# Rescheduling of the routing ranks, their counts and the closing step of each expert chunk

A Trainium2 kernel in raw Bass, reviewed for correctness before it was run.

## The reference

~~~python
import numpy as np
import jax
import jax.numpy as jnp
def _softmax(x, axis=-1):
    return jax.nn.softmax(x, axis=axis)
def _gelu(x):
    return jax.nn.gelu(x, approximate=True)
def _silu(x):
    return jax.nn.silu(x)
def _sigmoid(x):
    return jax.nn.sigmoid(x)
def _layernorm(x, axis=-1, eps=1e-05):
    m = jnp.mean(x, axis=axis, keepdims=True)
    v = jnp.var(x, axis=axis, keepdims=True)
    return (x - m) / jnp.sqrt(v + eps)
def _scatter_add(tgt, idx, src, axis=0):
    return tgt.at[idx].add(src)
def _segment_sum(src, seg, n):
    return jax.ops.segment_sum(src, seg, n)
kernel_name = 'mk_adj_ffn_d1_adj_r2_c822c0'
def setup_inputs(seed: int=0):
    np.random.seed(seed)
    _w = jnp.asarray
    def _rec_inputs():
        import jax
        import jax.numpy as jnp
        _gk = jax.random.key(seed)
        x = 7.22e-05 + 1 * jax.random.normal(jax.random.fold_in(_gk, 1), (128, 128, 128), jnp.float32)
        _a = jax.random.bernoulli(jax.random.fold_in(_gk, 2), 0.0625, (128, 128, 128))
        _a = jnp.logical_or(_a, jnp.swapaxes(_a, -1, -2))
        _a = jnp.logical_or(_a, jnp.eye(128, dtype=bool))
        _af = _a.astype(jnp.float32)
        _af = _af * jax.random.uniform(jax.random.fold_in(_gk, 3), (128, 128, 128), jnp.float32, 0.05, 1)
        adj = _af
        return (x, adj)
    x, adj = _rec_inputs()
    def _L0_gnn_setup():
        import jax, jax.numpy as jnp
        import numpy as np
        B, K, H = (32, 512, 128)
        LN_EPS = 1e-05
        def layer_norm(x, gamma, beta):
            mu = jnp.mean(x, axis=-1, keepdims=True)
            var = jnp.mean(jnp.square(x - mu), axis=-1, keepdims=True)
            return (x - mu) * jax.lax.rsqrt(var + LN_EPS) * gamma + beta
        key = jax.random.key(seed)
        k1, k2, k3, k4 = jax.random.split(key, 4)
        x = jax.random.normal(k1, (B, K, H), dtype=jnp.float32)
        adj = jax.random.uniform(k2, (B, K, K), dtype=jnp.float32)
        s = 1.0 / np.sqrt(H)
        W_rel = jax.random.normal(k3, (H, H), dtype=jnp.float32) * s
        b_rel = jnp.zeros((H,), dtype=jnp.float32)
        W_root = jax.random.normal(k4, (H, H), dtype=jnp.float32) * s
        ln_gamma = jnp.ones((H,), dtype=jnp.float32)
        ln_beta = jnp.zeros((H,), dtype=jnp.float32)
        return {'x': x, 'adj': adj, 'W_rel': W_rel, 'b_rel': b_rel, 'W_root': W_root, 'ln_gamma': ln_gamma, 'ln_beta': ln_beta}
    _L0_gnn_all = _L0_gnn_setup()
    _L0_gnn_in = {k: v for k, v in _L0_gnn_all.items() if k in ('W_rel', 'b_rel', 'W_root', 'ln_gamma', 'ln_beta')}
    del _L0_gnn_all
    def _L0_ffn_setup():
        import jax, jax.numpy as jnp
        import numpy as np
        B, S, D, E, H, K = (4, 2048, 128, 8, 256, 2)
        key = jax.random.key(seed)
        ks = jax.random.split(key, 6)
        x = jax.random.normal(ks[0], (B, S, D), jnp.float32)
        Wg = jax.random.normal(ks[1], (D, E), jnp.float32) * 0.02
        bg = jnp.zeros((E,), jnp.float32)
        W1 = jax.random.normal(ks[2], (E, D, H), jnp.float32) * 0.02
        b1 = jnp.zeros((E, H), jnp.float32)
        W2 = jax.random.normal(ks[3], (E, H, D), jnp.float32) * 0.02
        b2 = jnp.zeros((E, D), jnp.float32)
        return {'x': x, 'Wg': Wg, 'bg': bg, 'W1': W1, 'b1': b1, 'W2': W2, 'b2': b2}
    _L0_ffn_all = _L0_ffn_setup()
    _L0_ffn_in = {k: v for k, v in _L0_ffn_all.items() if k in ('Wg', 'bg', 'W1', 'b1', 'W2', 'b2')}
    del _L0_ffn_all
    return {'x': x, 'adj': adj, 'L0_gnn_W_rel': _L0_gnn_in['W_rel'], 'L0_gnn_b_rel': _L0_gnn_in['b_rel'], 'L0_gnn_W_root': _L0_gnn_in['W_root'], 'L0_gnn_ln_gamma': _L0_gnn_in['ln_gamma'], 'L0_gnn_ln_beta': _L0_gnn_in['ln_beta'], 'L0_ffn_Wg': _L0_ffn_in['Wg'], 'L0_ffn_bg': _L0_ffn_in['bg'], 'L0_ffn_W1': _L0_ffn_in['W1'], 'L0_ffn_b1': _L0_ffn_in['b1'], 'L0_ffn_W2': _L0_ffn_in['W2'], 'L0_ffn_b2': _L0_ffn_in['b2']}
def reference(x, adj, L0_gnn_W_rel, L0_gnn_b_rel, L0_gnn_W_root, L0_gnn_ln_gamma, L0_gnn_ln_beta, L0_ffn_Wg, L0_ffn_bg, L0_ffn_W1, L0_ffn_b1, L0_ffn_W2, L0_ffn_b2):
    import jax
    import jax.numpy as jnp
    def _L0_gnn_ref(x, adj, W_rel, b_rel, W_root, ln_gamma, ln_beta):
        import jax, jax.numpy as jnp
        import numpy as np
        B, K, H = (32, 512, 128)
        LN_EPS = 1e-05
        def layer_norm(x, gamma, beta):
            mu = jnp.mean(x, axis=-1, keepdims=True)
            var = jnp.mean(jnp.square(x - mu), axis=-1, keepdims=True)
            return (x - mu) * jax.lax.rsqrt(var + LN_EPS) * gamma + beta
        h = layer_norm(x, ln_gamma, ln_beta)
        agg = jnp.einsum('bij,bjh->bih', adj, h)
        conv = jnp.einsum('bkh,ho->bko', agg, W_rel) + b_rel + jnp.einsum('bkh,ho->bko', h, W_root)
        return x + jax.nn.relu(conv)
    def _L0_ffn_ref(x, Wg, bg, W1, b1, W2, b2):
        import jax, jax.numpy as jnp
        import numpy as np
        B, S, D, E, H, K = (4, 2048, 128, 8, 256, 2)
        Bv, Sv, Dv = x.shape
        gate_scores = x @ Wg + bg
        _, idx = jax.lax.top_k(gate_scores, K)
        mask = jax.nn.one_hot(idx, E, dtype=x.dtype).sum(axis=-2)
        xf = x.reshape(-1, Dv)
        mf = mask.reshape(-1, E)
        h = jax.nn.gelu(jnp.einsum('td,edh->teh', xf, W1) + b1[None], approximate=False)
        y = jnp.einsum('teh,ehd->ted', h, W2) + b2[None]
        out = jnp.einsum('ted,te->td', y, mf)
        return out.reshape(Bv, Sv, Dv)
    x = x + _L0_gnn_ref(_layernorm(x, axis=-1), adj, L0_gnn_W_rel, L0_gnn_b_rel, L0_gnn_W_root, L0_gnn_ln_gamma, L0_gnn_ln_beta)
    x = x + _L0_ffn_ref(_layernorm(x, axis=-1), L0_ffn_Wg, L0_ffn_bg, L0_ffn_W1, L0_ffn_b1, L0_ffn_W2, L0_ffn_b2)
    return x
_drawn_inputs = setup_inputs
def setup_inputs(seed=0):
    import zlib
    import numpy as np
    out = dict(_drawn_inputs(seed))
    spreads = {'L0_gnn_b_rel': (0.0, 0.299),
     'L0_gnn_ln_gamma': (1.0, 0.2),
     'L0_gnn_ln_beta': (0.0, 0.1),
     'L0_ffn_bg': (0.0, 0.1),
     'L0_ffn_b1': (0.0, 0.8),
     'L0_ffn_b2': (0.0, 0.1)}
    factors = {'L0_ffn_W1': 2.962}
    for name, (base, spread) in spreads.items():
        noise = np.random.default_rng([zlib.crc32(name.encode()), seed]).standard_normal(out[name].shape)
        drawn = base * np.exp(spread * noise) if base else spread * noise
        out[name] = jnp.asarray(drawn.astype(out[name].dtype))
    for name, factor in factors.items():
        out[name] = (out[name] * factor).astype(out[name].dtype)
    return out
~~~

## The kernel before

This version passed the check below.

Parts that the change does not touch are left out, as marked.

~~~python
from contextlib import ExitStack
import numpy as np
import concourse.bass as bass
from concourse import mybir
F32 = mybir.dt.float32
BF16 = mybir.dt.bfloat16
U32 = mybir.dt.uint32
I32 = mybir.dt.int32
ALU = mybir.AluOpType
ACT = mybir.ActivationFunctionType
AX = mybir.AxisListType
P = 128
GRAPHS = 128
TOKENS = GRAPHS * P
UB = 4
UNITS = GRAPHS // UB
A_DEEP = 8
A_LOOPS = UNITS // A_DEEP
LOADS = 4
DEEP = 4
E = 8
HID = 256
HT = HID // P
EPS = 1e-5
PAIRS = [(a, b) for a in range(E) for b in range(a + 1, E)]
NG = len(PAIRS)
C = 256
CJ = C // P
REGION = C + TOKENS
CHUNKS = (TOKENS - NG) // C + NG
CHUNKS += -CHUNKS % DEEP
CQUADS = CHUNKS // DEEP
ROW = 132
ID, MEAN, RSTD = P, P + 1, P + 2
PACK = HID + HT * P + HT
BIG = 1e38
T_IDENT = 0
T_TRI = T_IDENT + P
T_W = T_TRI + P
T_CODE = T_W + E
T_BASE = T_CODE + NG
T_VALS = T_BASE + NG
T_CHUNK = T_VALS + 5 * NG
T_ROW = T_CHUNK + 1
T_COLS = T_ROW + CJ
def constants():
# ... lines 47 to 60 left out
    return t, ids, pad
def back(k, q, d, deep):
    return (k, q - d) if q >= d else (k - 1, q - d + deep)
def exists(k, q, d, deep, n):
# ... lines 65 to 67 left out
def slot(k, q, d=0):
    return exists(k, q, d, A_DEEP, UNITS + 2)
def chunk(k, q, d=0):
    return exists(k, q, d, DEEP, CHUNKS)
def build(nc, x, adj, W_rel, b_rel, W_root, gamma, beta, Wg, bg, W1, b1, W2, b2, table, ids, pad, out):
    rows_dram = nc.dram_tensor("rows_by_group", [NG * REGION, ROW], F32, kind="Internal").ap()
    with ExitStack() as ctx:
        def sb(name, shape, dt=F32):
            return ctx.enter_context(nc.sbuf_tensor(name, shape, dt))
        def sem(name):
            return ctx.enter_context(nc.semaphore(name))
# ... lines 79 to 125 left out
        PB = 2 * UB
# ... lines 127 to 169 left out
        bank = [ctx.enter_context(nc.psum_tensor(f"bank{i}", [P, 512], F32)) for i in range(8)]
# ... lines 171 to 240 left out
        SMALL = 8
        block = ctx.enter_context(nc.Block())
        @block.sync
        def _(sp):
# ... lines 245 to 266 left out
            def load_rows(k, q):
                if chunk(k, q, DEEP):
                    sp.wait_ge(s_xb, DEEP * (k - 1) + q + 1)
                first = sp.value_load(chunk_tab[0:1, bass.ds(4 * (DEEP * k + q), 1)], min_val=0,
# ... lines 271 to 281 left out
        def _(pool):
# ... lines 283 to 289 left out
            def scatter(k, q):
                n, pair = A_DEEP * k + q, A_DEEP // 2 * k + q // 2
                if unit(k, q, A_DEEP):
                    pool.wait_ge(s_scat[q], 16 * UB * k)
# ... lines 294 to 297 left out
                pool.wait_ge(s_meta, n + 1)
                pool.wait_ge(s_pos, pair + 1)
                pool.sem_inc(s_turn_pool, 1)
                for b in range(UB):
# ... lines 302 to 321 left out
        def _(act):
# ... lines 323 to 387 left out
            def slots(k):
                for q in range(A_DEEP):
                    if unit(k, q):
                        transposed(k, q)
                    if unit(k, q, 2):
                        x1_transposed(*back(k, q, 2, A_DEEP))
                    if unit(k, q, 1):
                        roots(*back(k, q, 1, A_DEEP))
                        residual(*back(k, q, 1, A_DEEP))
                    if unit(k, q, 3):
                        row_stats(*back(k, q, 3, A_DEEP))
                    if slot(k, q):
                        stds(k, q)
            slots(0)
            with act.Fori(1, A_LOOPS) as k:
                slots(k)
            slots(A_LOOPS)
            def second_weights(k, q):
                n = DEEP * k + q
                if chunk(k, q, DEEP):
                    act.wait_ge(s_y, n + 1 - DEEP)
                e = act.value_load(chunk_tab[0:1, bass.ds(4 * n + 2, 1)], min_val=0, max_val=E - 1)
                act.activation(wbuf[:, q, 1], experts[:, bass.ds(e, 1)].rearrange("p o c -> p (o c)"), ACT.Copy)\
                    .then_inc(s_w2, 1)
            def chunk_xT(k, q):
                n, t = DEEP * k + q, q % 2
                act.wait_ge(s_psxs, n + 1)
                if chunk(k, q, 2):
                    act.wait_ge(s_h, n - 1)
                act.activation(xsT[:, t], ps_xs[t], ACT.Copy).then_inc(s_xsT, 1)
            def gelus(k, q):
                n, t = DEEP * k + q, q % 2
                act.wait_ge(s_w, n + 1)
                act.wait_ge(s_h, n + 1)
                if chunk(k, q, 2):
                    act.wait_ge(s_y, n - 1)
                for s in range(2):
                    for h in range(HT):
                        last = act.activation(gT[:, t, s, h], ps_h[t][s][:, h], ACT.Gelu,
                                              bias=wbuf[:, q, s, HID + HT * P + h:HID + HT * P + h + 1])
                last.then_inc(s_gel, 1)
            def chunk_slots(k):
                for q in range(DEEP):
                    second_weights(k, q)
                    chunk_xT(k, q)
                    if chunk(k, q, 1):
                        gelus(*back(k, q, 1, DEEP))
            act.wait_ge(s_tbm, 16)
            act.wait_ge(s_exp, 16 * (3 + 2 * HT))
            chunk_slots(0)
            with act.Fori(1, CQUADS) as k:
                chunk_slots(k)
            gelus(*back(CQUADS, 0, 1, DEEP))
        @block.vector
        def _(dve):
            dve.wait_ge(s_tab, 16)
            dve.wait_ge(s_ready, 6)
            dve.tensor_copy(tri[:, :], tab[:, T_TRI:T_TRI + P]).then_inc(s_setup, 1)
            dve.tensor_scalar(tri_rest[:, :], tab[:, T_TRI:T_TRI + P], -1.0, 1.0, ALU.mult, ALU.add)\
                .then_inc(s_setup, 1)
            dve.tensor_copy(base_row[:, :, :], tab[0:1, None, T_BASE:T_BASE + NG].to_broadcast([1, PB, NG]))\
                .then_inc(s_setup, 1)
            dve.tensor_scalar(center[:, :], ident, -1.0 / P, None, ALU.add).then_inc(s_setup, 1)
            dve.wait_ge(s_small, 16 * SMALL)
            dve.tensor_scalar(w_gam[:, :, :], w_in[:, :, :], gam[:, :], None, ALU.mult).then_inc(s_setup, 1)
            dve.tensor_copy(bet_mat[:, :], bet[:, :].to_broadcast([P, P])).then_inc(s_setup, 1)
            dve.wait_ge(s_fold, 1)
            dve.tensor_copy(w_cen[:, :, :], ps_w).then_inc(s_setup, 1)
            dve.tensor_copy(const_b[:, 0], ps_cb[:, 0]).then_inc(s_setup, 1)
            dve.tensor_tensor(const_b[:, 1], ps_cb[:, 1], brel_b[:, :], ALU.add).then_inc(s_setup, 1)
            dve.tensor_copy(wg[:, :], ps_wg).then_inc(s_setup, 1)
            dve.wait_ge(s_setup, 10)
            dve.tensor_copy(const_hml[:, 0], const_b[:, 1]).then_inc(s_setup, 1)
            dve.wait_ge(s_setup, 11)
            dve.tensor_tensor(part[:, :], const_b[:, 1], const_hml[:, 0], ALU.subtract).then_inc(s_setup, 1)
            dve.wait_ge(s_setup, 12)
            dve.tensor_copy(const_hml[:, 1], part[:, :]).then_inc(s_setup, 1)
            dve.wait_ge(s_setup, 13)
            dve.tensor_tensor(part[:, :], part[:, :], const_hml[:, 1], ALU.subtract).then_inc(s_setup, 1)
            dve.wait_ge(s_setup, 14)
            dve.tensor_copy(const_hml[:, 2], part[:, :]).then_inc(s_setup, 1)
            dve.wait_ge(s_setup, 15)
            dve.tensor_scalar(const_k[:, :], const_hml[:, 0], tab[:, T_IDENT:T_IDENT + 1], None, ALU.mult)\
                .then_inc(s_setup, 1)
            for i in range(1, 3):
                dve.wait_ge(s_setup, 15 + i)
                dve.scalar_tensor_tensor(const_k[:, :], const_hml[:, i], tab[:, T_IDENT + i:T_IDENT + i + 1],
                                         const_k[:, :], ALU.mult, ALU.add).then_inc(s_setup, 1)
            w_bc = tab[:, None, T_W:T_W + E].to_broadcast([P, PB, E])
            def x1(k, q):
                n, t = A_DEEP * k + q, q % 2
                dve.wait_ge(s_conv, n + 1)
                dve.wait_ge(s_xr, n + 1)
                if unit(k, q, A_DEEP):
                    dve.wait_ge(s_scat[q], 16 * UB * k)
                dve.scalar_tensor_tensor(row[:, q, :, 0:P], ps_c, 0.0, xr[:, t], ALU.max, ALU.add)\
                    .then_inc(s_x1, 1)
            def rstds(k, q):
                n, t = A_DEEP * k + q, q % 2
                dve.wait_ge(s_std, n + 1)
                dve.reciprocal(rstd[:, t], std[:, t]).then_inc(s_rstd, 1)
            def coefs(k, q):
                n, t = A_DEEP * k + q, q % 2
                dve.wait_ge(s_rstd, n + 1)
                dve.tensor_scalar(xr_scale[:, t], rstd[:, t, 0], 1.0, None, ALU.add)
                dve.scalar_tensor_tensor(xr_bias[:, t], mv[:, t, 0, :, 0], -1.0, rstd[:, t, 0], ALU.mult, ALU.mult)\
                    .then_inc(s_coef, 1)
            def product(k, q, b):
                n, t = A_DEEP * k + q, q % 2
                if b == 0:
                    dve.wait_ge(s_pspr, n + 1)
                    if unit(k, q, 2):
                        dve.wait_ge(s_conv, n - 1)
                last = dve.scalar_tensor_tensor(pr[:, t, b], ps_p[:, b], rstd[:, t, 2, b:b + 1],
                                                const_b[:, 0], ALU.mult, ALU.add)
                if b == UB - 1:
                    last.then_inc(s_pr, 1)
            def stats1(k, q, b):
                if b == 0:
                    m = q % LOADS
                    dve.wait_ge(s_x[m], 16 * (A_DEEP // LOADS * k + q // LOADS + 1))
                return dve.bn_stats(st[:, q % 2, 0, b], xin[:, q % LOADS, b])
            def stats2(k, q, b):
                u = (q - 2) % A_DEEP
                if b == 0:
                    dve.wait_ge(s_x1, A_DEEP * k + q - 1)
                return dve.bn_stats(st[:, q % 2, 1, b], row[:, u, b, 0:P])
            def aggregate(k, q, w, b):
                return dve.bn_aggr(mv[:, q % 2, w, b], st[:, q % 2, w, b])
            def variances(k, q):
                n, t = A_DEEP * k + q, q % 2
                dve.wait_ge(s_bn, 2 * n + 2)
                dve.tensor_scalar(var[:, t, 0:2], mv[:, t, :, :, 1], EPS, None, ALU.add)
                dve.tensor_scalar(var[:, t, 2], mv[:, t, 0, :, 1], 1.0 + EPS, EPS * EPS, ALU.mult, ALU.add)\
                    .then_inc(s_var, 1)
            TOP_STEPS = 13
            def top2(pair):
                def per_graph(v):
                    return v[:, :, None].to_broadcast([P, PB, E])
                base = TOP_STEPS * pair
                def after(i):
                    dve.wait_ge(s_top, base + i)
                dve.wait_ge(s_gate, 2 * pair + 2)
                dve.wait_ge(s_rstd, 2 * pair + 4)
                dve.tensor_tensor(gx[:, :, :].rearrange("p (t b) e -> p t b e", t=2),
                                  ps_g.rearrange("p (t b) e -> p t b e", t=2),
                                  rstd[:, :, 1, :, None].to_broadcast([P, 2, UB, E]), ALU.mult).then_inc(s_gread, 1)
                yield
                dve.wait_ge(s_gread, pair + 1)
                dve.tensor_tensor(g1[:, :, :], gx[:, :, :], bgb[:, None, :].to_broadcast([P, PB, E]), ALU.add)\
                    .then_inc(s_top, 1)
                yield
                after(1)
                dve.tensor_reduce(m1[:, :], g1[:, :, :], AX.X, ALU.max).then_inc(s_top, 1)
                yield
                after(2)
                dve.tensor_tensor(eq[:, :, :], g1[:, :, :], per_graph(m1), ALU.is_equal).then_inc(s_top, 1)
                yield
                after(3)
                dve.tensor_tensor(eqw[:, :, :], eq[:, :, :], w_bc, ALU.mult).then_inc(s_top, 1)
                yield
                after(4)
                dve.tensor_reduce(w1[:, :], eqw[:, :, :], AX.X, ALU.max).then_inc(s_top, 1)
                yield
                after(5)
                dve.tensor_tensor(eq[:, :, :], w_bc, per_graph(w1), ALU.is_equal).then_inc(s_top, 1)
                yield
                after(6)
                dve.scalar_tensor_tensor(g2[:, :, :], eq[:, :, :], -BIG, g1[:, :, :], ALU.mult, ALU.add)\
                    .then_inc(s_top, 1)
                yield
                after(7)
                dve.tensor_reduce(m2[:, :], g2[:, :, :], AX.X, ALU.max).then_inc(s_top, 1)
                yield
                after(8)
                dve.tensor_tensor(eq[:, :, :], g2[:, :, :], per_graph(m2), ALU.is_equal).then_inc(s_top, 1)
                yield
                after(9)
                dve.tensor_tensor(eqw[:, :, :], eq[:, :, :], w_bc, ALU.mult).then_inc(s_top, 1)
                yield
                after(10)
                dve.tensor_reduce(w2[:, :], eqw[:, :, :], AX.X, ALU.max).then_inc(s_top, 1)
                yield
                after(11)
                dve.tensor_tensor(wx[:, :], w1[:, :], w2[:, :], ALU.max)
                dve.tensor_tensor(wn[:, :], w1[:, :], w2[:, :], ALU.min).then_inc(s_top, 1)
                yield
                after(12)
                dve.scalar_tensor_tensor(code[:, :], wx[:, :], float(E), wn[:, :], ALU.mult, ALU.add)\
                    .then_inc(s_top, 1)
                yield
                after(13)
                if not isinstance(pair, int) or pair > 0:
                    dve.wait_ge(s_cnt, pair)
                dve.tensor_tensor(onehot[:, :, :], tab[:, None, T_CODE:T_CODE + NG].to_broadcast([P, PB, NG]),
                                  code[:, :, None].to_broadcast([P, PB, NG]), ALU.is_equal).then_inc(s_hot, 1)
                yield
            def ranks_of_own(pair):
                dve.wait_ge(s_rank, pair + 1)
                dve.tensor_tensor(rank_m[:, :, :], ps_r, onehot[:, :, :], ALU.mult).then_inc(s_rread, 1)
            def positions(pair, buf):
                dve.wait_ge(s_rread, pair + 1)
                with nc.allow_low_precision(reason="whole numbers below 2^24, summed in float32"):
                    dve.tensor_reduce(pos[:, buf], rank_m[:, :, :], AX.X, ALU.add).then_inc(s_pos, 1)
            def slots(k):
                for q in range(A_DEEP):
                    n = A_DEEP * k + q
                    choosing = q % 2 == 0 and unit(k, q, 4)
                    placing = q % 2 == 1 and unit(k, q, 5)
                    pair = A_DEEP // 2 * k + q // 2 - 2
                    choice = top2(pair) if choosing else iter(())
                    if unit(k, q, 2):
                        x1(*back(k, q, 2, A_DEEP))
                    if slot(k, q, 1):
                        rstds(*back(k, q, 1, A_DEEP))
                    if placing:
                        ranks_of_own(pair)
                    if slot(k, q):
                        for b in range(UB):
                            if unit(k, q):
                                last = stats1(k, q, b)
                            if b == 0 and unit(k, q, 1):
                                coefs(*back(k, q, 1, A_DEEP))
                            if b > 0:
                                next(choice, None)
                    if placing:
                        positions(pair, (q // 2 - 2) % 4)
                    for b in range(UB):
                        if unit(k, q, 1):
                            product(*back(k, q, 1, A_DEEP), b)
                        next(choice, None)
                    if slot(k, q):
                        for b in range(UB):
                            if unit(k, q, 2):
                                last = stats2(k, q, b)
                            if b % 2:
                                next(choice, None)
                        last.then_inc(s_bn, 1)
                        dve.wait_ge(s_bn, 2 * n + 1)
                        if unit(k, q, 4):
                            dve.wait_ge(s_meta, n - 3)
                        dve.sem_inc(s_turn_dve, 1)
                        for w in range(2):
                            for b in range(UB):
                                if unit(k, q, 2 * w):
                                    last = aggregate(k, q, w, b)
                                if b % 2:
                                    next(choice, None)
                        last.then_inc(s_bn, 1)
                        next(choice, None)
                        variances(k, q)
                    for _ in choice:
                        pass
            dve.wait_ge(s_exp, 16 * (3 + 2 * HT))
            g = 0
            for a in range(E - 1):
                n = E - 1 - a
                last = dve.tensor_tensor(b2_pair[:, g:g + n], b2b[:, a:a + 1].to_broadcast([P, n, P]),
                                         b2b[:, a + 1:E], ALU.add)
                g += n
            last.then_inc(s_b2, 1)
            slots(0)
            with dve.Fori(1, A_LOOPS) as k:
                slots(k)
            slots(A_LOOPS)
            STEPS = 0
            def step(ins):
                nonlocal STEPS
                STEPS += 1
                ins.then_inc(s_tb, 1)
                dve.wait_ge(s_tb, STEPS)
            base = tab[:, T_BASE:T_BASE + NG]
            chunk_no = tab[:, T_CHUNK:T_CHUNK + 1]
            vals = tab[:, T_VALS:T_VALS + 5 * NG].rearrange("p (v g) -> p v g", v=5)
            dve.wait_ge(s_cnt, UNITS // 2)
            step(dve.tensor_tensor(cnt[:, :], ps_r[:, 0], base, ALU.subtract))
            step(dve.tensor_scalar(cnt_up[:, :], cnt[:, :], float(C - 1), None, ALU.add))
            step(dve.tensor_scalar(nch_i[:, :], cnt_up[:, :], C.bit_length() - 1, None, ALU.logical_shift_right))
            step(dve.tensor_copy(nch[:, :], nch_i[:, :]))
            step(dve.tensor_tensor_scan(c_end[:, :], nch[:, :], zero_g[:, :], 0.0, ALU.add, ALU.add))
            step(dve.tensor_tensor(c_beg[:, :], c_end[:, :], nch[:, :], ALU.subtract))
            dve.tensor_scalar(in_beg[:, :], c_beg[:, :], chunk_no, None, ALU.is_le)
            dve.tensor_scalar(in_end[:, :], c_end[:, :], chunk_no, None, ALU.is_gt)
            dve.tensor_scalar(at[:, :], c_beg[:, :], chunk_no, -float(C), ALU.subtract, ALU.mult)
            step(dve.tensor_scalar(last_at[:, :], cnt[:, :], -float(C), None, ALU.add))
            dve.tensor_tensor(in_g[:, :], in_beg[:, :], in_end[:, :], ALU.mult)
            step(dve.tensor_tensor(near[:, :], at[:, :], last_at[:, :], ALU.min))
            dve.tensor_tensor(vals[:, 4], at[:, :], near[:, :], ALU.subtract)
            step(dve.tensor_tensor(vals[:, 0], near[:, :], base, ALU.add))
            step(dve.tensor_tensor(picked[:, :, :], vals, in_g[:, None, :].to_broadcast([P, 5, NG]), ALU.mult))
            with nc.allow_low_precision(reason="whole numbers below 2^24, summed in float32"):
                dve.tensor_reduce(chunk_cols[:, :], picked[:, :, :], AX.X, ALU.add).then_inc(s_tbd, 1)
            dve.wait_ge(s_tbd, 1)
            dve.tensor_scalar(repeated[:, :], ident, chunk_cols[:, 4:5], None, ALU.mult).then_inc(s_rep, 1)
            dve.wait_ge(s_repb, 1)
            dve.tensor_tensor(drop[:, :, :], tab[:, None, T_ROW:T_ROW + CJ].to_broadcast([P, P, CJ]),
                              bank[0][:, 0:P, None].to_broadcast([P, P, CJ]), ALU.is_lt).then_inc(s_rep, 1)
            dve.wait_ge(s_rep, 2)
            dve.tensor_scalar(drop[:, :, :], drop[:, :, :], float(TOKENS), None, ALU.mult).then_inc(s_rep, 1)
            dve.wait_ge(s_rep, 3)
            dve.wait_ge(s_tbm, 16)
            def value(n, v, top):
                return dve.value_load(chunk_tab[0:1, bass.ds(4 * n + v, 1)], min_val=0, max_val=top)
            def prepare(k, q):
                n, t = DEEP * k + q, q % 2
                if chunk(k, q, DEEP):
                    dve.wait_ge(s_y, n + 1 - DEEP)
                e = value(n, 1, E - 1)
                dve.tensor_copy(wbuf[:, q, 0], experts[:, bass.ds(e, 1)].rearrange("p o c -> p (o c)"))\
                    .then_inc(s_w, 1)
                dve.wait_ge(s_rows[q], 16 * k + 16)
                if chunk(k, q, 2):
                    dve.wait_ge(s_psxs, n - 1)
                for j in range(CJ):
                    last = dve.tensor_scalar(xs[:, t, j], rows[:, q, j, 0:P], rows[:, q, j, MEAN:MEAN + 1],
                                             rows[:, q, j, RSTD:RSTD + 1], ALU.subtract, ALU.mult)
                last.then_inc(s_xs, 1)
                g = value(n, 3, NG - 1)
                dve.tensor_tensor(row_ids[:, q], rows_u[:, q, :, ID],
                                  drop[:, bass.ds(n, 1)].rearrange("p o j -> p (o j)"), ALU.add).then_inc(s_ids, 1)
                dve.tensor_tensor(xb[:, q], rows[:, q, :, 0:P],
                                  b2_pair[:, bass.ds(g, 1)].to_broadcast([P, CJ, P]), ALU.add).then_inc(s_xb, 1)
            def finish(k, q):
                n, t = DEEP * k + q, q % 2
                dve.wait_ge(s_y, n + 1)
                if chunk(k, q, DEEP):
                    dve.wait_ge(s_out[q], 16 * CJ * k)
                dve.wait_ge(s_ids, n + 1)
                dve.tensor_copy(out_ids[:, q], row_ids[:, q])
                dve.wait_ge(s_xb, n + 1)
                dve.tensor_tensor(ob[:, q], ps_y[t], xb[:, q], ALU.add).then_inc(s_ob, 1)
            def chunk_slots(k):
                for q in range(DEEP):
                    if chunk(k, q, 3):
                        finish(*back(k, q, 3, DEEP))
                    if chunk(k, q):
                        prepare(k, q)
            chunk_slots(0)
            with dve.Fori(1, CQUADS) as k:
                chunk_slots(k)
            chunk_slots(CQUADS)
        @block.tensor
        def _(pe):
            def transposes(k, q):
                n, m = A_DEEP * k + q, q % LOADS
                pe.wait_ge(s_adj[m], 16 * (A_DEEP // LOADS * k + q // LOADS + 1))
                if unit(k, q, 1):
                    pe.wait_ge(s_aT, n)
                for b in range(UB):
                    last = pe.transpose(ps_a[:, b], ain[:, m, b], ident)
                last.then_inc(s_psa, 1)
                pe.wait_ge(s_x[m], 16 * (A_DEEP // LOADS * k + q // LOADS + 1))
                if unit(k, q, 1):
                    pe.wait_ge(s_xT, n)
                for b in range(UB):
                    last = pe.transpose(ps_x[:, b], xin[:, m, b], ident)
                last.then_inc(s_psxT, 1)
            def products(k, q):
                n, t = A_DEEP * k + q, q % 2
                pe.wait_ge(s_xT, n + 1)
                if unit(k, q, 1):
                    pe.wait_ge(s_pr, n)
                    pe.wait_ge(s_root, n)
                for b in range(UB):
                    pe.matmul(ps_p[:, b], xT[:, t, b], w_cen[:, 0], start=True, stop=True)
                    last = pe.matmul(ps_q[:, b], xT[:, t, b], w_cen[:, 1], start=True, stop=True)
                last.then_inc(s_pspr, 1)
            def conv(k, q):
                n, t = A_DEEP * k + q, q % 2
                if unit(k, q, 1):
                    pe.wait_ge(s_x1, n)
                pe.matmul(ps_c, ones[:, :], const_k[:, None, :].to_broadcast([P, UB, P]), start=True, stop=False,
                          skip_group_check=True)
                pe.wait_ge(s_root, n + 1)
                pe.matmul(ps_c, ident, root[:, t], start=False, stop=False, skip_group_check=True)
                pe.wait_ge(s_aT, n + 1)
                pe.wait_ge(s_pr, n + 1)
                for b in range(UB):
                    last = pe.matmul(ps_c[:, b], aT[:, t, b], pr[:, t, b], start=False, stop=b == UB - 1,
                                     skip_group_check=True)
                last.then_inc(s_conv, 1)
            def x1_transposes(k, q):
                n = A_DEEP * k + q
                pe.wait_ge(s_x1, n + 1)
                if unit(k, q, 1):
                    pe.wait_ge(s_x1T, n)
                for b in range(UB):
                    last = pe.transpose(ps_x1[:, b], row[:, q, b, 0:P], ident)
                last.then_inc(s_psx1, 1)
            def gates(k, q):
                n, t = A_DEEP * k + q, q % 2
                pe.wait_ge(s_x1T, n + 1)
                if t == 0 and unit(k, q, 1):
                    pe.wait_ge(s_gread, A_DEEP // 2 * k + q // 2)
                for b in range(UB):
                    last = pe.matmul(ps_g[:, UB * t + b], x1T[:, t, b], wg[:, :], start=True, stop=True)
                last.then_inc(s_gate, 1)
            def ranks(pair):
                pe.wait_ge(s_hot, pair + 1)
                last = pe.matmul(ps_r, tri[:, :], onehot[:, :, :], start=False, stop=False, skip_group_check=True)
                for b in range(PB - 1):
                    m = PB - 1 - b
                    last = pe.matmul(ps_r[:, b + 1:PB], ones[:, :], onehot[:, b:b + 1].to_broadcast([P, m, NG]),
                                     start=False, stop=False, skip_group_check=True)
                last.then_inc(s_rank, 1)
            def counts(pair):
                pe.wait_ge(s_rread, pair + 1)
                pe.matmul(ps_r, tri_rest[:, :], onehot[:, :, :], start=False, stop=False, skip_group_check=True)
                for b in range(1, PB):
                    last = pe.matmul(ps_r[:, 0:b], ones[:, :], onehot[:, b:b + 1].to_broadcast([P, b, NG]),
                                     start=False, stop=False, skip_group_check=True)
                last.then_inc(s_cnt, 1)
            def slots(k):
                for q in range(A_DEEP):
                    pair = A_DEEP // 2 * k + q // 2
                    if unit(k, q):
                        transposes(k, q)
                    if q % 2 == 1 and unit(k, q, 5):
                        ranks(pair - 2)
                    if unit(k, q, 2):
                        x1_transposes(*back(k, q, 2, A_DEEP))
                    if unit(k, q, 2):
                        gates(*back(k, q, 2, A_DEEP))
                    if unit(k, q, 1):
                        conv(*back(k, q, 1, A_DEEP))
                    if unit(k, q):
                        products(k, q)
                    if q % 2 == 0 and unit(k, q, 6):
                        counts(pair - 3)
            pe.wait_ge(s_tab, 16)
            pe.wait_ge(s_ready, 6)
            pe.wait_ge(s_setup, 6)
            pe.matmul(ps_w, center[:, :], w_gam[:, :, :], start=True, stop=True)
            pe.matmul(ps_cb, bet_mat[:, :], w_in[:, :, :], start=True, stop=True)
            pe.wait_ge(s_small, 16 * SMALL)
            pe.matmul(ps_wg, center[:, :], wg_in[:, :], start=True, stop=True).then_inc(s_fold, 1)
            pe.wait_ge(s_setup, 18)
            pe.matmul(ps_r, ones_row[:, :], base_row[:, :, :], start=True, stop=False, skip_group_check=True)
            slots(0)
            with pe.Fori(1, A_LOOPS) as k:
                slots(k)
            slots(A_LOOPS)
            pe.wait_ge(s_rep, 1)
            pe.matmul(bank[0][:, 0:P], ones_f[:, :], repeated[:, :], start=True, stop=True).then_inc(s_repb, 1)
            def chunk_transpose(k, q):
                n, t = DEEP * k + q, q % 2
                pe.wait_ge(s_xs, n + 1)
                if chunk(k, q, 2):
                    pe.wait_ge(s_xsT, n - 1)
                for j in range(CJ):
                    last = pe.transpose(ps_xs[t][:, j * P:(j + 1) * P], xs[:, t, j], ident)
                last.then_inc(s_psxs, 1)
            def up(k, q):
                n, t = DEEP * k + q, q % 2
                pe.wait_ge(s_w, n + 1)
                pe.wait_ge(s_w2, n + 1)
                pe.wait_ge(s_xsT, n + 1)
                if chunk(k, q, 2):
                    pe.wait_ge(s_gel, n - 1)
                for s in range(2):
                    for h in range(HT):
                        last = pe.matmul(ps_h[t][s][:, h], wbuf[:, q, s, h * P:(h + 1) * P], xsT[:, t],
                                         start=True, stop=True)
                last.then_inc(s_h, 1)
            def down(k, q):
                n, t = DEEP * k + q, q % 2
                pe.wait_ge(s_gel, n + 1)
                if chunk(k, q, 2):
                    pe.wait_ge(s_ob, n - 1)
                for j in range(CJ):
                    for s in range(2):
                        for h in range(HT):
                            last = pe.matmul(ps_y[t][:, j], gT[:, t, s, h, j * P:(j + 1) * P],
                                             wbuf[:, q, s, HID + h * P:HID + (h + 1) * P],
                                             start=s + h == 0, stop=s + h == HT)
                last.then_inc(s_y, 1)
            def chunk_slots(k):
                for q in range(DEEP):
                    if chunk(k, q):
                        chunk_transpose(k, q)
                    if chunk(k, q, 1):
                        up(*back(k, q, 1, DEEP))
                    if chunk(k, q, 2):
                        down(*back(k, q, 2, DEEP))
            chunk_slots(0)
            with pe.Fori(1, CQUADS) as k:
                chunk_slots(k)
            chunk_slots(CQUADS)
INPUTS = ["x", "adj", "L0_gnn_W_rel", "L0_gnn_b_rel", "L0_gnn_W_root", "L0_gnn_ln_gamma", "L0_gnn_ln_beta",
          "L0_ffn_Wg", "L0_ffn_bg", "L0_ffn_W1", "L0_ffn_b1", "L0_ffn_W2", "L0_ffn_b2"]
def kernel(**inputs):
    import numpy as _np
    import concourse.bacc as _bacc
    from concourse import mybir as _mybir
    from concourse.bass_utils import run_bass_kernel_spmd as _run
    nc = _bacc.Bacc("TRN2", target_bir_lowering=False, num_devices=1)
    arrays, args = {}, []
    named = [(n, _np.ascontiguousarray(inputs[n])) for n in INPUTS]
    named += list(zip(["shape_table", "token_ids", "padding_rows"], constants()))
    for name, a in named:
        arrays[f"in_{name}"] = a
        args.append(nc.dram_tensor(f"in_{name}", a.shape, _mybir.dt.from_np(a.dtype), kind="ExternalInput").ap())
    out = nc.dram_tensor("out_rows", (TOKENS, P), _mybir.dt.float32, kind="ExternalOutput").ap()
    build(nc, *args, out)
    r = _run(nc, [arrays], core_ids=[0])
    return r.results[0]["out_rows"].reshape(GRAPHS, P, P)
~~~

## The change

The change removes stalls from two software pipelines without altering any arithmetic. In the graph phase, VectorE takes the ranks of a pair of units after the first statistics and reduces them to positions after the first product, and TensorE adds the pair's counts at the start of the following slot rather than at its end. In the expert phase, `finish` runs four chunks behind `prepare` instead of three, so that VectorE seldom waits for the down projection.

~~~diff
--- before.py
+++ after.py
@@ -599,10 +599,8 @@
                     if unit(k, q, 2):
                         x1(*back(k, q, 2, A_DEEP))
                     if slot(k, q, 1):
                         rstds(*back(k, q, 1, A_DEEP))
-                    if placing:
-                        ranks_of_own(pair)
                     if slot(k, q):
                         for b in range(UB):
                             if unit(k, q):
                                 last = stats1(k, q, b)
@@ -610,12 +608,14 @@
                                 coefs(*back(k, q, 1, A_DEEP))
                             if b > 0:
                                 next(choice, None)
                     if placing:
-                        positions(pair, (q // 2 - 2) % 4)
+                        ranks_of_own(pair)
                     for b in range(UB):
                         if unit(k, q, 1):
                             product(*back(k, q, 1, A_DEEP), b)
+                        if b == 0 and placing:
+                            positions(pair, (q // 2 - 2) % 4)
                         next(choice, None)
                     if slot(k, q):
                         for b in range(UB):
                             if unit(k, q, 2):
@@ -717,10 +717,10 @@
                 dve.wait_ge(s_xb, n + 1)
                 dve.tensor_tensor(ob[:, q], ps_y[t], xb[:, q], ALU.add).then_inc(s_ob, 1)
             def chunk_slots(k):
                 for q in range(DEEP):
-                    if chunk(k, q, 3):
-                        finish(*back(k, q, 3, DEEP))
+                    if chunk(k, q, 4):
+                        finish(*back(k, q, 4, DEEP))
                     if chunk(k, q):
                         prepare(k, q)
             chunk_slots(0)
             with dve.Fori(1, CQUADS) as k:
@@ -799,8 +799,10 @@
                 last.then_inc(s_cnt, 1)
             def slots(k):
                 for q in range(A_DEEP):
                     pair = A_DEEP // 2 * k + q // 2
+                    if q % 2 == 0 and unit(k, q, 6):
+                        counts(pair - 3)
                     if unit(k, q):
                         transposes(k, q)
                     if q % 2 == 1 and unit(k, q, 5):
                         ranks(pair - 2)
@@ -811,10 +813,8 @@
                     if unit(k, q, 1):
                         conv(*back(k, q, 1, A_DEEP))
                     if unit(k, q):
                         products(k, q)
-                    if q % 2 == 0 and unit(k, q, 6):
-                        counts(pair - 3)
             pe.wait_ge(s_tab, 16)
             pe.wait_ge(s_ready, 6)
             pe.wait_ge(s_setup, 6)
             pe.matmul(ps_w, center[:, :], w_gam[:, :, :], start=True, stop=True)
~~~

## The check

The check is the build for the chip, then a run in the instruction-level simulator with its race detector on. The run must end, and the outputs must be finite and agree with the reference within bounds. The ways it can end:

A. it passes
B. a data race: two accesses to the same memory (SBUF, PSUM or DRAM) that nothing orders, a PSUM bank conflict among them
C. a semaphore race: a wait that different increments can meet, or an increment or clear that is not ordered with a wait and can change what the wait sees
D. deadlock or hang: instructions wait on each other for ever, whether the build finds the cycle, the simulator stops, or the run times out
E. NaN or inf turns up in an output or on the way
F. wrong values: finite, but they differ from the reference by more than the check allows
G. a read of memory that was never written or still holds another tile's data, or an access out of bounds
H. the build refuses the kernel: no space, an operand or instruction that the hardware rules do not allow, or a check of the builder such as low-precision accumulation
I. the chip stops the program with an error

## The review, before the run

**`xb[:, q]` and `row_ids[:, q]`, four slots deep: least trust.** VectorE slot m now runs `finish(m-4)`, which reads `row_ids[:, q]` and `xb[:, q]`, and then `prepare(m)`, which writes both at the same q.

- Program order is right, because `finish` stands first in `chunk_slots`.
- No semaphore stands between the two. `prepare(m)` waits for s_y >= m-3, for s_rows[q], and for s_psxs >= m-1, which is `chunk_transpose(m-2)`. None of these follows `finish(m-4)`.
- At distance 3 a chain did exist. `prepare(m-1)` raised s_xs after `finish(m-4)`, `chunk_transpose(m-1)` waited for it, `down(m-3)` followed on TensorE, and `finish(m-3)` waited for that s_y before `prepare(m)`.
- What remains is a write after a read on one in-order engine, with three or four other VectorE instructions between them. The Trainium skill's VectorE page measures stale data for an unsynchronised read after write, which is the other direction. An earlier read that sees a later write would need the engine to overtake itself.
- The new-data direction keeps its waits: `dve.wait_ge(s_ids, n + 1)` and `dve.wait_ge(s_xb, n + 1)`.
- Only a detector that refuses all same-engine overlaps would object.

**Chunk indices.** `back(k, q, 4, 4)` gives (k-1, q) for every q. `chunk_slots(0)` finishes nothing. The loop finishes chunks 0 to CHUNKS-5, and the tail finishes the last four. CHUNKS is a multiple of DEEP, so each chunk is finished once.

**`ps_y[t]` and s_ob.** `down(m-2)`, in TensorE slot m, waits for s_ob >= m-3, which is `finish(m-4)` in VectorE slot m. That needs s_y >= m-3, raised by `down(m-4)` in TensorE slot m-2. `chunk_transpose(m)` already waits for `prepare(m)`, which follows that `finish`. There is no cycle. At the start, `down(2)` waits for `finish(0)` in slot 4, and `finish(0)` needs only `down(0)` from slot 2.

**`ob`, `out_ids`, s_out.** `finish(k-1, q)` waits for 16·CJ·(k-1), the sum of earlier scatters from that slot. At k = 1 this is zero, a value the earlier version also met.

**`rows[:, q]`.** SP still waits for s_xb of chunk m-4, and `finish` does not read `rows`.

**`ps_r` and `onehot`.** For pair p, the order is `ranks(p)` in TensorE slot 2p+5, `ranks_of_own(p)` in VectorE slot 2p+5, `counts(p)` at the start of TensorE slot 2p+6, and `ranks(p+1)` in slot 2p+7. `counts` waits for s_rread >= p+1, so it cannot add while VectorE reads. The next `onehot` write waits for s_cnt >= p+1, now met earlier. The accumulation order is unchanged.

**Deadlock through the earlier `counts`.** It now holds back `transposes(2p+6)` until `ranks_of_own(p)`. VectorE reaches that point after `x1(2p+3)`, which needs `conv(2p+3)` in TensorE slot 2p+4, then `rstds(2p+4)`, `stats1(2p+5)`, and `ranks(p)` in TensorE slot 2p+5. Nothing there needs TensorE slot 2p+6. `conv(2p+4)` waits for products that VectorE issues after `ranks_of_own`, but `ranks(p)` stands before that `conv`.

**`rank_m` and `pos`.** `positions` waits for s_rread >= pair+1. The next `rank_m` write follows s_rank, which follows the `onehot` of VectorE slot 2p+6, so it is ordered. `pos` has four slots, and `x1` waits for s_scat of units 2p-8 and 2p-7 before pair p reuses the slot of pair p-4. Pool still waits for s_pos.

**Tail of the graph phase.** In slot 35 there are no statistics and no product, but `positions(15)` is still issued at b == 0. `counts(15)` is issued in slot 36, so s_cnt reaches 16, as the table code requires.

**Semaphores and numerics.** The touched semaphores s_rread, s_pos, s_cnt and s_ob each keep one incrementing engine and the same totals. Values and dtypes are untouched. Any s_turn waits in the hidden lines are the part that could not be read. `positions` still precedes the `s_turn_dve` increment in its slot.

Chances: A 0.72, B 0.16, C 0.02, D 0.05, E 0.01, F 0.02, G 0.01, H 0.01, I 0.00.

Forecast: A

## The result

The version failed with a data race.

~~~text
RaceCondition: Single-core race (core 0)
WRITE(row_ids) without proper synchronization with prior op READ(row_ids) which is DVE instruction #1191, but this WRITE is only synchronized with DVE instructions through #1183.
Prior Instruction I-2985 : DVE TensorCopy wait:S[ids_taken]>=R[DVE_tmp_2978] out=[dt.uint32@out_ids_set:[[8, 128], [1, 2]]] in=[dt.uint32@row_ids_set:[[8, 128], [1, 2]]] 
Current Instruction I-3042 : DVE TensorTensor out=[dt.uint32@row_ids_set:[[8, 128], [1, 2]]] in=[dt.uint32@rows_set+128:[[1056, 128], [132, 2]], dt.float32@drop_set:R[DVE_tmp_3047][[256, 128], [1, 2]]] op=AluOpType.add  update:S[ids_taken]++1
~~~

## The repair

A later version passed the same check. Against the failing version:

~~~diff
--- before.py
+++ after.py
@@ -697,18 +697,20 @@
                     .then_inc(s_w, 1)
                 dve.wait_ge(s_rows[q], 16 * k + 16)
                 if chunk(k, q, 2):
                     dve.wait_ge(s_psxs, n - 1)
                 for j in range(CJ):
                     last = dve.tensor_scalar(xs[:, t, j], rows[:, q, j, 0:P], rows[:, q, j, MEAN:MEAN + 1],
                                              rows[:, q, j, RSTD:RSTD + 1], ALU.subtract, ALU.mult)
                 last.then_inc(s_xs, 1)
                 g = value(n, 3, NG - 1)
+                if chunk(k, q, DEEP):
+                    dve.wait_ge(s_ob, n + 1 - DEEP)
                 dve.tensor_tensor(row_ids[:, q], rows_u[:, q, :, ID],
                                   drop[:, bass.ds(n, 1)].rearrange("p o j -> p (o j)"), ALU.add).then_inc(s_ids, 1)
                 dve.tensor_tensor(xb[:, q], rows[:, q, :, 0:P],
                                   b2_pair[:, bass.ds(g, 1)].to_broadcast([P, CJ, P]), ALU.add).then_inc(s_xb, 1)
             def finish(k, q):
                 n, t = DEEP * k + q, q % 2
                 dve.wait_ge(s_y, n + 1)
                 if chunk(k, q, DEEP):
                     dve.wait_ge(s_out[q], 16 * CJ * k)
~~~

## Why

**The fault.** The change moves the closing step from three chunks back to four: `finish(*back(k, q, 4, DEEP))`. `row_ids` and `xb` have DEEP = 4 slots. In VectorE slot m, `finish(m-4)` therefore reads `row_ids[:, q]` and `xb[:, q]`, and `prepare(m)` overwrites the same two slots a few instructions later. Program order is right, but no semaphore shows the writer that the read has finished.

**The first case, m = 4 (k = 1, q = 0).** Before the `row_ids` write, VectorE has waited for:

- s_y >= 1, s_ids >= 1 and s_xb >= 1, which come from chunk 0;
- s_rows[0] >= 32, whose load waited for s_xb >= 1;
- s_psxs >= 3, which is `chunk_transpose(2)`. That waited for s_xs >= 3, the last `tensor_scalar` of `prepare(2)`.

No wait reaches further than the last; s_y >= 1 reaches equally far, since `down(0)` stands after `chunk_transpose(2)` on TensorE. Count the VectorE datapath instructions after that `tensor_scalar`. `prepare(2)` has two left (`row_ids`, `xb`). Slot 3 has no `finish`, and `prepare(3)` has five. The next is the `tensor_copy` of `finish(0)`, the eighth.

The tool says the read is #1191 and the write is ordered only through #1183, a gap of eight. This count leaves out waits and register loads. In a later slot, slot m-1 also holds a `finish`, and the gap would be ten. The printed patterns agree: neither `out_ids_set` nor `row_ids_set` shows an offset, which is q = 0. The update `S[ids_taken]++1` marks the `row_ids` add, whose code says `.then_inc(s_ids, 1)`.

**Why the earlier version passed.** At distance three, `finish(0)` ran in slot 3, ahead of `prepare(3)`. In slot 4, `finish(1)` waited for s_y >= 2. `down(1)` raises that in TensorE slot 3, after `chunk_transpose(3)`, which waited for s_xs >= 4 from `prepare(3)`. That instruction follows `finish(0)` on VectorE, so the old read was covered. Nothing was written to order the reuse: the chain came from the distance, and the change removed it.

**The repair.** `dve.wait_ge(s_ob, n + 1 - DEEP)` in `prepare(m)` waits for s_ob >= m-3, the add of `finish(m-4)`. That add reads `xb[:, q]`. It also follows the copy of `row_ids[:, q]` on the same in-order engine, so one wait, placed before both writes, covers both slots. It cannot deadlock, because the add stands earlier in VectorE's own program. The guard `chunk(k, q, DEEP)` skips chunks that have no predecessor in the slot. This is a real ordering edge, not a setting that hides the report.

**What is unrelated.** The repair leaves the moved `ranks_of_own`, `positions` and `counts` as they are and keeps the distance of four. That version passes, so the moved lines are not part of the fault, and the distance of four passes once the wait is there.

**Not settled.** The `xb` pair lacks an ordering edge in the same way, but the tool stopped at `row_ids`. Whether it would have been reported next is not run. Going back to distance three inside this version is also not run.

## On a chip

Harm on a chip is not shown, and it looks unlikely. The Trainium skill's page on VectorE perf modes measures stale data for an unsynchronised read after write and says one intervening op removes it, whereas this is a write after a read with four VectorE datapath instructions in between. No page or run measures this case, so only the checker is known to object.

## The review in hindsight

The review found the place and the mechanism. It put `xb[:, q]` and `row_ids[:, q]` first, listed the waits, named s_psxs >= m-1 as `chunk_transpose(m-2)`, and described the chain that existed at distance three. It then chose A and left B at 0.16.

The step that went wrong is setting the unordered pair aside with "Only a detector that refuses all same-engine overlaps would object." It argued from what the hardware would probably do ("An earlier read that sees a later write would need the engine to overtake itself"), while the check runs a race detector. That this detector accepts program order on one engine was assumed.

Nothing cited supports that assumption. By the review's own account, the passing version ordered this very pair through s_xs, `chunk_transpose`, `down` and s_y, so its pass said nothing about an unordered pair. `finish` also waits on VectorE's own increments, with `dve.wait_ge(s_ids, n + 1)` and `dve.wait_ge(s_xb, n + 1)`. The letter for "two accesses to the same memory (SBUF, PSUM or DRAM) that nothing orders" already described the finding.

The parts on `ps_r`, the moved `counts` and the chunk indices were right.

## What to carry to other kernels

When a pipeline stage is moved to a greater distance, compare its new distance behind the stage that writes each buffer it reads with the number of slots in that buffer. When the two become equal, the last read and the next write fall in the same slot, and a semaphore chain that used to order them may be gone. In hand-synchronised code, program order on one engine did not satisfy this race detector even for a write after a read. Trace a wait to the last reader, or add one on that reader's own completion semaphore.
